# A change to a kernel

A Trainium2 kernel in raw Bass. Each change is traced through the code before it is run; then its result is given, and at the end why.

## The inputs

From the reference program:

~~~python
kernel_name = 'mk_gnn_resnorm_d2_gnn_r32_b1bfe8'
~~~

The reference program's inputs, by name, type and shape:

~~~text
x: float32 [3125, 16]
src: int32 [100000]
dst: int32 [100000]
edge_attr_16: float32 [100000, 16]
L0_gnn_W_msg: float32 [16, 256]
L0_gnn_b_msg: float32 [256]
L0_gnn_W_attn: float32 [16, 256]
L0_gnn_b_attn: float32 [256]
L1_gnn_eps1: float32 []
L1_gnn_w1a: float32 [16, 16]
L1_gnn_b1a: float32 [16]
L1_gnn_w1b: float32 [16, 16]
L1_gnn_b1b: float32 [16]
L1_gnn_eps2: float32 []
L1_gnn_w2a: float32 [16, 16]
L1_gnn_b2a: float32 [16]
L1_gnn_w2b: float32 [16, 16]
L1_gnn_b2b: float32 [16]
~~~

## The kernel

This version passes the check below. Parts that the changes do not touch are left out, as marked.

~~~python
from contextlib import ExitStack
import concourse.bass as bass
from concourse import mybir
F32 = mybir.dt.float32
BF16 = mybir.dt.bfloat16
FP16 = mybir.dt.float16
I32 = mybir.dt.int32
ALU = mybir.AluOpType
ACT = mybir.ActivationFunctionType
AX = mybir.AxisListType
P = 128
N = 3125
E = 100000
F = 16
C = F * F
NT = -(-N // P)
NP = NT * P
G = 8
GROUPS = (E + N * (G - 1)) // G
T = -(-GROUPS // (3 * P)) * 3
S = T * P
ROW = 102
KROWS = 100
SR = 256
SROWS = -(-E // SR)
STEPS = -(-(T + NT) // 4) * 4
WIN = 20
NW = NP // WIN
WG = 16
CW = WIN * NT
EU = 3
UNITS = -(-E // (EU * P))
ET = UNITS * EU
LOOPS = ((E // G) // (3 * P) + 1, T // 3)
JOINS = ((E // G // P + NT + 3) // 4, STEPS // 4)
CH = 3 * P
BIG = 1.0e30
FAR = 3.0e38
FLAG = N
PREP = 8
PP = 125
PC = E // PP // PREP
EPS = 1e-5
EXACT = 256
BLOCKS = [(n0, min(512, NP - n0)) for n0 in range(0, NP, 512)]
NB = len(BLOCKS)
assert GROUPS <= S and PP * PC * PREP == E and NW % WG == 0 and NW * WIN == NP
def ge(eng, sema, value):
    if not isinstance(value, int) or value > 0:
        eng.wait_ge(sema, value)
def program(nc, x, src, dst, ef, w_msg, b_msg, w_att, b_att, gin, out):
    with ExitStack() as ctx:
        def sem(name):
            return ctx.enter_context(nc.semaphore(name))
        def sb(name, shape, dt, at=ctx):
            return at.enter_context(nc.sbuf_tensor(name, shape, dt))
        def dram(name, shape, dt):
            return nc.dram_tensor(name, shape, dt).ap()
        edge_rows = dram("edge_rows", (E + G, ROW), BF16)
        x_table = dram("x_table", (FLAG + N, F), F32)
        dst_rows = dram("dst_rows", (SROWS, SR), I32)
        start_row_d = dram("start_row_d", (NP + 8,), F32)
        g0_row_d = dram("g0_row_d", (NP,), F32)
# ... lines 64 to 70 left out
        bank = [ctx.enter_context(nc.psum_tensor(f"bank{i}", [P, 512], F32)) for i in range(8)]
        turned = bank[4][:, :].bitcast(BF16)
        identf = sb("identf", [P, P], F32)
        identb = sb("identb", [P, P], BF16)
        iotaf = sb("iotaf", [P, P], F32)
        iota_key = sb("iota_key", [P, CW], FP16)
        iota_lo = sb("iota_lo", [P, P], FP16)
        ones_row = sb("ones_row", [1, P], F32)
        w500 = sb("w500", [P, NW], F32)
        wst = sb("wst", [KROWS, 2 * C], BF16)
# ... lines 81 to 84 left out
        win_unit = sb("win_unit", [1, NW + 1], I32)
        kb = sb("kb", [P, ET], F32)
        lo = sb("lo", [P, ET], BF16)
        setup = ExitStack()
        r_a = sb("r_a", [1, NP + 8], F32, setup)
        r_b = sb("r_b", [1, NP], F32, setup)
        r_c = sb("r_c", [1, NP], F32, setup)
        r_g = sb("r_g", [1, NP], F32, setup)
        r_i = sb("r_i", [1, NP], I32, setup)
        ef_in = sb("ef_in", [PP, 2, PC, F], F32, setup)
        resid = sb("resid", [PP, PC, F], F32, setup)
        rows = sb("rows", [PP, 2, PC, ROW], BF16, setup)
        src_i = sb("src_i", [PP, PREP, PC], I32, setup)
        node_id = sb("node_id", [P, NT], F32, setup)
        pads = sb("pads", [P, 512], F32, setup)
        ones_t = sb("ones_t", [PP, N * F // PP], F32, setup)
        pad_end = sb("pad_end", [1, 8], F32, setup)
        pads_i = sb("pads_i", [1, SR], I32, setup)
        found_r = sb("found_r", [P, NT], F32, setup)
# ... lines 104 to 126 left out
        gm = sb("gm", [P, 4, T], F32, tables)
        gid = sb("gid", [P, T], F32, tables)
        estf = sb("estf", [P, T], F32, tables)
        eslot = sb("eslot", [P, T, G], F32, tables)
        wf = sb("wf", [F + 1, 2 * C], F32, tables)
        wh = sb("wh", [F + 1, 3, 2 * C], BF16, tables)
        wflag = sb("wflag", [1, 2 * C], BF16, tables)
# ... lines 134 to 147 left out
        level1 = ExitStack()
        blk = sb("blk", [P, 3, G, ROW], BF16, level1)
        eft = sb("eft", [KROWS, 3, G, P], BF16, level1)
        hb = sb("hb", [P, 3, G, F], F32, level1)
        em = sb("em", [P, 3, G, 2, C], F32, level1)
        mx = sb("mx", [P, 2, C], F32, level1)
        spb = sb("spb", [P, 3, 3 * C], F32, level1)
        estc = sb("estc", [P, 3], I32, level1)
        idxi = sb("idxi", [P, 3, G], I32, level1)
        est_i = sb("est_i", [P, T + 1], I32, level1)
        empty = sb("empty", [P, T * G], I32, level1)
        level1.close()
        scans = ExitStack()
        fence = sb("fence", [P, S + 1], BF16, scans)
# ... lines 162 to 177 left out
        ginx = ExitStack()
# ... lines 179 to 201 left out
        extra = sb("extra", [3 * F, 512], F32, ginx)
        hn = sb("hn", [P, NT, F], F32, ginx)
        hn2 = sb("hn2", [P, NT, F], F32, ginx)
        ginx.close()
        (
            const_ready, pool_step, dve_step, in_x, in_last, in_src, pad_out, last_ready, last_bcast,
            rows_found, search_in, start_ready, start_turned, start_kept, start_out, row_in, row_ready,
            row_out, nm_in, nm_turned, scatter_ready, scattered, table_in, carry_ready, carry_turned,
            carry_scanned, carry_back, owner_ready, owner_out, owner_in, fence_ready, fence_out,
# ... lines 211 to 215 left out
            hot_used, win_ps, win_ev, gin_in, xs_ready, conv_ps, conv_ev, xt_ps, xt_ev, hid_ps, hid_ev, map2,
            lsm_e, lsm_s, lsm_l, y_ready, out_done, zero_ready, x_zero, lo_ready, sq_done, acc_zero,
            tile_hot_ready, step_owners, left_ready, left_or, left_out, left_past, any_ready, any_turned,
            flag_ready, zeros_out, left_in, left_ps, left_kept, sums_out, extra_in, agg_ready
        ) = [sem(n) for n in (
            "const_ready pool_step dve_step in_x in_last in_src pad_out last_ready last_bcast rows_found "
            "search_in start_ready start_turned start_kept start_out row_in row_ready row_out nm_in nm_turned "
            "scatter_ready scattered table_in carry_ready carry_turned carry_scanned carry_back owner_ready "
            "owner_out owner_in fence_ready fence_out owners_turned tables_ready w_in w_split w_out wk_ready "
# ... lines 225 to 228 left out
            "win_ps win_ev gin_in xs_ready conv_ps conv_ev xt_ps xt_ev hid_ps hid_ev map2 lsm_e lsm_s lsm_l "
            "y_ready out_done zero_ready x_zero lo_ready sq_done acc_zero tile_hot_ready step_owners left_ready "
            "left_or left_out left_past any_ready any_turned flag_ready zeros_out left_in left_ps left_kept "
            "sums_out extra_in agg_ready").split()]
        ef_ld = [sem(f"ef_ld{i}") for i in range(2)]
        rows_out = [sem(f"rows_out{i}") for i in range(2)]
        blk_in = [sem(f"blk_in{i}") for i in range(3)]
        h_in = [sem(f"h_in{i}") for i in range(3)]
        spill_out = [sem(f"spill_out{i}") for i in range(3)]
        md_in = [sem(f"md_in{i}") for i in range(4)]
        def loops(eng):
            return eng.value_load(counts[0:1, 0:1], min_val=LOOPS[0] - 3, max_val=LOOPS[1] - 3) + 3
        def joins(eng):
            return eng.value_load(counts[0:1, 1:2], min_val=JOINS[0] - 3, max_val=JOINS[1] - 3) + 3
        def dense_windows(eng):
            return eng.value_load(counts[0:1, 2:3], min_val=0, max_val=NW - 1) + 1
        def window_units(engine, v):
            return nc.values_load_multi_w_load_instructions(win_unit[0:1, bass.ds(WG * v, WG + 1)], [engine], min_val=0,
                                                            max_val=UNITS - 1)[1]
        block = ctx.enter_context(nc.Block())
        @block.sync
        def _(sp):
# ... lines 251 to 255 left out
            sp.dma_start(dst_rows[0:SROWS - 1, :], dst[0:(SROWS - 1) * SR].rearrange("(r c) -> r c", c=SR)).then_inc(pad_out, 16)
            sp.dma_start(dst_rows[SROWS - 1:SROWS, 0:last], dst[(SROWS - 1) * SR:E].rearrange("(a c) -> a c", a=1)).then_inc(pad_out, 16)
            sp.dma_start(dst_rows[SROWS - 1:SROWS, last:SR], pads_i[0:1, 0:SR - last]).then_inc(pad_out, 16)
            sp.dma_start(x_table[0:N, :], x).then_inc(x_out, 16)
            sp.dma_start(x_table[FLAG:FLAG + N, :].rearrange("(p r) f -> p (r f)", p=PP), ones_t[:, :]).then_inc(x_out, 16)
            sp.dma_start(group_table.rearrange("(t p) k -> t (p k)", p=P), pads[0:T, 0:4 * P]).then_inc(x_out, 16)
            sp.dma_start(edge_rows[E:E + G, :].rearrange("(a e) r -> a (e r)", a=1),
                         pads[0:1, 0:G * ROW // 2].bitcast(BF16)).then_inc(x_out, 16)
            sp.wait_ge(start_kept, 1)
            sp.dma_start(start_row_d[0:NP].rearrange("(t p) -> t p", p=P), start_t[:, :]).then_inc(start_out, 16)
            sp.dma_start(start_row_d[NP:NP + 8].rearrange("(a p) -> a p", a=1), pad_end[0:1, :]).then_inc(start_out, 16)
            sp.wait_ge(start_out, 32)
            sp.dma_start(r_a[0:1, :], start_row_d.rearrange("(a p) -> a p", a=1)).then_inc(row_in, 16)
            sp.dma_start(r_b[0:1, :], start_row_d[1:NP + 1].rearrange("(a p) -> a p", a=1)).then_inc(row_in, 16)
            sp.wait_ge(row_ready, 1)
            sp.dma_start(g0_row_d.rearrange("(a p) -> a p", a=1), r_g[0:1, :]).then_inc(row_out, 16)
            sp.dma_start(slot_row_d.rearrange("(a p) -> a p", a=1), r_c[0:1, :]).then_inc(row_out, 16)
            sp.wait_ge(row_out, 32)
            sp.dma_start(nm4[:, 0, :], g0_row_d.rearrange("(t p) -> t p", p=P)).then_inc(nm_in, 16)
            sp.dma_start(nm4[:, 1, :], slot_row_d.rearrange("(t p) -> t p", p=P)).then_inc(nm_in, 16)
            sp.dma_start(nm4[:, 2, :], start_row_d[1:NP + 1].rearrange("(t p) -> t p", p=P)).then_inc(nm_in, 16)
            sp.dma_start(nm4[:, 3, :], start_row_d[0:NP].rearrange("(t p) -> t p", p=P)).then_inc(nm_in, 16)
            sp.wait_ge(scattered, 16 * NT)
            sp.dma_start(gt[:, :, :], group_table.rearrange("(t p) k -> t p k", p=P)).then_inc(table_in, 16)
            sp.wait_ge(owner_ready, 1)
            sp.dma_start(owner_d[1:S + 1].rearrange("(t p) -> t p", p=P), gs[:, 0, :]).then_inc(owner_out, 16)
            sp.dma_start(owner_d[0:1].rearrange("(a p) -> a p", a=1), minus_1[0:1, 0:1]).then_inc(owner_out, 16)
            sp.wait_ge(owner_out, 32)
            sp.dma_start(own_p[:, :], owner_d[0:S].rearrange("(t p) -> t p", p=P)).then_inc(owner_in, 16)
            sp.wait_ge(fence_ready, 1)
            sp.dma_start(fence_d[0:S].rearrange("(t p) -> t p", p=P), fence_r[:, :]).then_inc(fence_out, 16)
            sp.dma_start(fence_d[S:S + 1].rearrange("(a p) -> a p", a=1), fence_end[0:1, 0:1]).then_inc(fence_out, 16)
            def spill(t, b):
                sp.wait_ge(sums_kept, t + 1)
                sp.dma_start(group_sums[bass.ds(t, 1)].rearrange("a p c -> p (a c)"), spb[:, b, :]).then_inc(spill_out[b], 16)
            for t in range(3):
                spill(t, t)
            n3 = loops(sp)
            with sp.Fori(1, n3) as i:
                for b in range(3):
                    spill(3 * i + b, b)
            for b in range(3):
                sp.wait_ge(spill_out[b], 16 * n3)
            sp.wait_ge(fence_out, 32)
            sp.dma_start(fence[:, :], fence_d.rearrange("(a p) -> a p", a=1).to_broadcast([P, S + 1])).then_inc(fence_in, 16)
            sp.wait_ge(scans_ready, 1)
            def load(k, b):
                ge(sp, node_ps, k - 3)
                sp.nop(nofuse=True)
                tile = sp.value_load(step_tile[0:1, bass.ds(k, 1)], min_val=0, max_val=T - 1)
                sp.dma_start(md[:, b, :], group_sums[bass.ds(tile, 1)].rearrange("a p c -> p (a c)")).then_inc(md_in[b], 16)
# ... lines 307 to 354 left out
        def _(pool):
            done = [0]
            def link(ins):
                done[0] += 1
                ins.then_inc(pool_step, 1)
                pool.wait_ge(pool_step, done[0])
            def iota(t, pattern, channel=0):
                link(pool.iota(t, pattern, base=0, channel_multiplier=channel, allow_small_or_imprecise_dtypes=True))
            link(pool.memset(pads[:, :], 0.0))
            link(pool.memset(pad_end[:, :], float(E)))
            link(pool.memset(pads_i[:, :], 2 * NP))
            link(pool.memset(rl_i[:, :], 2 * NP))
            link(pool.memset(ones_row[:, :], 1.0))
            link(pool.memset(ones_t[:, :], 1.0))
            iota(iotaf[:, :], [[1, P]])
            iota(iota_key[:, :], [[1, CW]])
            iota(iota_lo[:, :], [[1, P]])
            iota(node_id[:, :], [[P, NT]], 1)
            iota(w500[:, :], [[CW, NW]])
            for m in (identf, identb):
# ... lines 375 to 377 left out
            pool.sem_inc(const_ready, 4)
            pool.memset(rows[:, :, :, 96:99], 1.0).then_inc(pre_fill, 1)
            pool.memset(rows[:, :, :, 99:100], 0.0).then_inc(pre_fill, 1)
            pool.wait_ge(rows_found, 1)
            pool.wait_ge(pad_out, 48)
            for t in range(NT):
                pool.indirect_dma_start(srow[:, t, :], None, dst_rows,
                                        bass.IndirectOffsetOnAxis(ap=found_i[:, t:t + 1], axis=0)).then_inc(search_in, 16)
            pool.wait_ge(row_ready, 1)
            iota(gid[:, :], [[P, T]], 1)
            iota(eslot[:, :, :], [[0, T], [1, G]])
            iota(kst[:, :], [[1, STEPS]])
            link(pool.memset(wflag[:, 0:C], -BIG / FLAG))
            link(pool.memset(wflag[:, C:2 * C], 0.0))
            link(pool.memset(fence_end[:, :], -BIG))
            link(pool.memset(minus_1[:, :], -1.0))
            link(pool.memset(er[:, 0, :, :], 0))
            link(pool.memset(er[:, 1, :, :], -4 * NP))
            pool.sem_inc(fill_ready, 3)
            pool.wait_ge(scatter_ready, 1)
            pool.wait_ge(x_out, 64)
            for t in range(NT):
                pool.indirect_dma_start(group_table, bass.IndirectOffsetOnAxis(ap=slot_i[:, t:t + 1], axis=0),
                                        pay[:, t, :], None, bounds_check=S - 1, oob_is_err=False).then_inc(scattered, 16)
            pool.wait_ge(tables_ready, 1)
            base = done[0]
            def fetch(t, b):
                ge(pool, rows_turned, t - 2)
                pool.nop(nofuse=True)
                pool.tensor_copy(estc[:, b:b + 1], est_i[:, bass.ds(t, 1)]).then_inc(pool_step, 1)
                pool.wait_ge(pool_step, base + 1 if isinstance(t, int) and t == 0 else base + 2 * t)
                pool.nop(nofuse=True)
                pool.indirect_dma_start(blk[:, b, :, :].rearrange("p g r -> p (g r)"), None, edge_rows,
                                        bass.IndirectOffsetOnAxis(ap=estc[:, b:b + 1], axis=0)).then_inc(blk_in[b], 16)
            def gather(t, b, i):
                pool.wait_ge(blk_in[b], 16 * (i + 1))
                ge(pool, h_in[b], 16 * G * i)
                ge(pool, slot_scored, G * (t - 2))
                pool.nop(nofuse=True)
                srcs = blk[:, b, :, :].rearrange("p g r -> p (g r)").bitcast(I32)\
                    .rearrange("p (g r) -> p g r", g=G)[:, :, KROWS // 2]
                pool.tensor_tensor(idxi[:, b, :], srcs, empty[:, bass.ds(t * G, G)], ALU.add).then_inc(pool_step, 1)
                pool.wait_ge(pool_step, base + 2 * t + 3)
                pool.nop(nofuse=True)
                for j in range(G):
                    pool.indirect_dma_start(hb[:, b, j, :], None, x_table,
                                            bass.IndirectOffsetOnAxis(ap=idxi[:, b, j:j + 1], axis=0)).then_inc(h_in[b], 16)
            n3 = loops(pool)
            n4 = joins(pool)
            fetch(0, 0)
            for t in range(3):
                fetch(t + 1, (t + 1) % 3)
                gather(t, t, 0)
            with pool.Fori(1, n3) as i:
                for b in range(3):
                    fetch(3 * i + b + 1, (b + 1) % 3)
                    gather(3 * i + b, b, i)
            pool.wait_ge(blk_in[0], 16 * n3 + 16)
            pool.nop(nofuse=True)
            pool.wait_ge(fence_in, 16)
            past = -(-(S + 1) * 2 // (8 * C)) + 1
            pool.memset(acc[:, past:NT + 1, :], 0.0).then_inc(acc_zero, 1)
            pool.wait_ge(scans_ready, 1)
            pool.memset(acc[:, 2:past, :], 0.0).then_inc(acc_zero, 1)
            pool.wait_ge(mc_done, 4 * n4)
            pool.nop(nofuse=True)
            pool.memset(x_sb[:, :, :], 0.0).then_inc(x_zero, 1)
        @block.tensor
        def _(pe):
            pe.wait_ge(const_ready, 4)
            pe.wait_ge(last_ready, 1)
# ... lines 449 to 476 left out
            def turn(t, b):
                pe.wait_ge(flag_done, t + 1)
                ge(pe, eft_done, t)
                for j in range(G):
                    mm = pe.transpose(turned[0:KROWS, j * P:(j + 1) * P], blk[:, b, j, 0:KROWS], identb[:, :])
                mm.then_inc(rows_turned, 1)
            def message(t, b, j):
                if j == 0:
                    pe.wait_ge(eft_done, t + 1)
                ge(pe, slot_scored, G * t + j - 3)
                pe.matmul(bank[j % 4][:, :], eft[:, b, j, :], wst[:, :], start=True, stop=True).then_inc(slot_product, 1)
# ... lines 488 to 502 left out
            def step(t, b, before=3, left=3):
                def totals(*slots):
                    for j in slots:
                        if before >= 2:
                            total(t - 2, (b + 1) % 3, j)
                totals(0, 1, 2)
                if before >= 1:
                    turn_max(t - 1, (b + 2) % 3)
                totals(3)
                for j in (4, 5):
                    message(t, b, j)
                totals(4)
                for j in (6, 7):
                    message(t, b, j)
                totals(5)
                if left >= 2:
                    turn(t + 2, (b + 2) % 3)
                totals(6)
                for j in range(4):
                    if left >= 1:
                        message(t + 1, (b + 1) % 3, j)
                totals(7)
# ... lines 525 to 547 left out
            def to_nodes(k, b):
                pe.wait_ge(wmul_done, k + 1)
                ge(pe, node_add, k - 3)
                pe.matmul(bank[4 + b][:, :], own_hot[:, b, :], md[:, b, C:3 * C], start=True, stop=True).then_inc(node_ps, 1)
            def join(k, b, more=True):
                if more:
                    turn_back(k + 2, (b + 2) % 4)
                to_nodes(k, b)
# ... lines 556 to 635 left out
        def _(act):
            ef_v = ef.rearrange("(p c e) f -> p c (e f)", p=PP, c=PREP)
            rows_v = edge_rows[0:E, :].rearrange("(p c e) r -> p c (e r)", p=PP, c=PREP)
            act.dma_start(src_i[:, :, :], src.rearrange("(p c e) -> p c e", p=PP, c=PREP)).then_inc(in_src, 16)
            for c in range(2):
                act.dma_start(ef_in[:, c, :, :].rearrange("p e f -> p (e f)"), ef_v[:, c]).then_inc(ef_ld[c], 16)
            act.wait_ge(pre_fill, 2)
            def raise_rows(c):
                b = c % 2
                act.wait_ge(ef_ld[b], 16 * (c // 2 + 1))
                ge(act, rows_out[b], 16 * (c // 2))
                act.activation(rows[:, b, :, 0:3 * F].rearrange("p e (k f) -> p e k f", k=3),
                               ef_in[:, b, :, :].unsqueeze(2).to_broadcast([PP, PC, 3, F]), ACT.Copy).then_inc(rows_high, 1)
                act.wait_ge(rows_resid, c + 1)
                act.activation(rows[:, b, :, 3 * F:5 * F].rearrange("p e (k f) -> p e k f", k=2),
                               resid[:, :, :].unsqueeze(2).to_broadcast([PP, PC, 2, F]), ACT.Copy).then_inc(rows_mid, 1)
                if c + 2 < PREP:
                    act.wait_ge(rows_high, c + 1)
                    act.dma_start(ef_in[:, b, :, :].rearrange("p e f -> p (e f)"), ef_v[:, c + 2]).then_inc(ef_ld[b], 16)
                act.wait_ge(rows_done, 2 * (c + 1))
                act.dma_start(rows_v[:, c], rows[:, b, :, :].rearrange("p e r -> p (e r)")).then_inc(rows_out[b], 16)
            for c in range(5):
                raise_rows(c)
# ... lines 659 to 678 left out
            def flags(t, b, i):
                act.wait_ge(blk_in[b], 16 * (i + 1))
                act.nop(nofuse=True)
                act.activation(blk[:, b, :, KROWS - 1], empty[:, bass.ds(t * G, G)], ACT.Copy).then_inc(flag_done, 1)
            def keep_turned(t, b):
                act.wait_ge(rows_turned, t + 1)
                ge(act, slot_product, G * (t - 2))
                act.activation(eft[:, b, :, :].rearrange("p g e -> p (g e)"), turned[0:KROWS, :], ACT.Copy).then_inc(eft_done, 1)
            def exps(t, b):
                for q in range(2):
                    act.wait_ge(shifted, 2 * t + q + 1)
                    act.activation(em[:, b, 4 * q:4 * q + 4, 0, :], em[:, b, 4 * q:4 * q + 4, 0, :], ACT.Exp).then_inc(exp_done, 1)
            def keep_max(t, b):
                act.wait_ge(max_turned, t + 1)
                act.nop(nofuse=True)
                act.activation(mt[:, :, bass.ds(t * P, P)], bank[6][:, 0:2 * P].rearrange("p (h g) -> p h g", h=2),
                               ACT.Copy).then_inc(max_kept, 1)
            def keep_sums(t, b, i):
                act.wait_ge(sum_done, t + 1)
                ge(act, spill_out[b], 16 * i)
                act.activation(spb[:, b, C:3 * C], bank[5][:, :], ACT.Copy).then_inc(sums_kept, 1)
            def step(t, b, i, before=3, left=3):
                if left >= 2:
                    keep_turned(t + 2, (b + 2) % 3)
                if before >= 1:
                    keep_max(t - 1, (b + 2) % 3)
                if before >= 2:
                    keep_sums(t - 2, (b + 1) % 3, i - 1 if b < 2 else i)
                exps(t, b)
                if left >= 3:
                    flags(t + 3, b, i + 1)
# ... lines 710 to 732 left out
            def factors(k, b):
                act.wait_ge(sub_done, k + 1)
                act.activation(md[:, b, 0:C], md[:, b, 0:C], ACT.Exp).then_inc(wexp_done, 1)
# ... lines 736 to 747 left out
            act.wait_ge(ln_var, 1)
            act.activation(st2[:, :], st1[:, :], ACT.Sqrt).then_inc(ln_sd, 1)
            act.wait_ge(zero_ready, 1)
            act.sem_inc(lo_ready, 1)
            def keep_counts(w, b):
                act.wait_ge(win_ps, w + 1)
                act.nop(nofuse=True)
                act.activation(cnt[:, :, bass.ds(w * WIN, WIN)],
                               bank[b][:, 0:CW].rearrange("p (n h) -> p h n", h=NT), ACT.Copy).then_inc(win_ev, 1)
# ... lines 757 to 796 left out
        def _(dve):
            done = [0]
            def link(ins):
                done[0] += 1
                ins.then_inc(dve_step, 1)
                dve.wait_ge(dve_step, done[0])
# ... lines 803 to 811 left out
            link(dve.tensor_tensor(less[:, :, 3 * fold:4 * fold], less[:, :, 0:fold], less[:, :, fold:2 * fold], ALU.add))
            link(dve.tensor_reduce(found_r[:, :], less[:, :, 3 * fold:SROWS], AX.X, ALU.add))
            dve.tensor_copy(found_i[:, :], found_r[:, :]).then_inc(rows_found, 1)
            dve.wait_ge(in_src, 16)
            def split_rows(c):
                b = c % 2
                dve.wait_ge(rows_high, c + 1)
                ge(dve, rows_mid, c)
                ge(dve, rows_done, 2 * c)
                dve.tensor_tensor(resid[:, :, :], ef_in[:, b, :, :], rows[:, b, :, 0:F], ALU.subtract).then_inc(rows_resid, 1)
                dve.tensor_copy(rows[:, b, :, :].rearrange("p e r -> p (e r)").bitcast(I32)
                                .rearrange("p (e r) -> p e r", e=PC)[:, :, KROWS // 2], src_i[:, c, :]).then_inc(rows_done, 1)
                dve.wait_ge(rows_mid, c + 1)
                dve.tensor_tensor(rows[:, b, :, 5 * F:6 * F], resid[:, :, :], rows[:, b, :, 3 * F:4 * F],
                                  ALU.subtract).then_inc(rows_done, 1)
# ... lines 827 to 925 left out
            link(dve.memset(est_i[:, T:T + 1], 0))
            link(dve.tensor_scalar(est_i[:, 0:T], estf[:, :], float(E), None, ALU.min))
            link(dve.tensor_tensor(eslot[:, :, :], eslot[:, :, :], estf[:, :].unsqueeze(2).to_broadcast([P, T, G]), ALU.add))
            link(dve.tensor_tensor(eslot[:, :, :], eslot[:, :, :], gm[:, 2, :].unsqueeze(2).to_broadcast([P, T, G]), ALU.is_ge))
            link(dve.tensor_scalar(empty[:, :], eslot[:, :, :].rearrange("p t g -> p (t g)"), float(FLAG), None, ALU.mult))
            dve.wait_ge(step_owners, 1)
            link(dve.tensor_copy(step_own[:, :], bank[6][:, 0:STEPS]))
            link(dve.tensor_tensor(step_own[:, :], bank[6][:, 2 * STEPS:3 * STEPS], step_own[:, :], ALU.subtract))
# ... lines 934 to 949 left out
            def score(t, b, j):
                dve.wait_ge(slot_product, G * t + j + 1)
                dve.tensor_tensor(em[:, b, j, :, :].rearrange("p a (i o) -> p a i o", i=F),
                                  bank[j % 4][:, :].rearrange("p (a i o) -> p a i o", a=2, i=F),
                                  hb[:, b, j, :].unsqueeze(1).unsqueeze(3).to_broadcast([P, 2, F, F]),
                                  ALU.mult).then_inc(slot_scored, 1)
            def weigh(t, b, q):
                dve.wait_ge(exp_done, 2 * t + q + 1)
                dve.tensor_tensor(em[:, b, 4 * q:4 * q + 4, 1, :], em[:, b, 4 * q:4 * q + 4, 1, :],
                                  em[:, b, 4 * q:4 * q + 4, 0, :], ALU.mult).then_inc(weighed, 1)
            def step(t, b, i, before=3):
                dve.wait_ge(h_in[b], 16 * G * (i + 1))
                ge(dve, sum_done, t - 2)
                for j in range(5):
                    score(t, b, j)
                dve.wait_ge(slot_scored, G * t + 4)
                dve.tensor_tensor(mx[:, :, :], em[:, b, 0:2, 0, :], em[:, b, 2:4, 0, :], ALU.max).then_inc(max_taken, 1)
                for q in range(2):
                    for j in ((5, 6), (7,))[q]:
                        score(t, b, j)
                    if q == 1 and before >= 1:
                        weigh(t - 1, (b + 2) % 3, 0)
                    dve.wait_ge(slot_scored, G * t + 6 + 2 * q)
                    dve.wait_ge(max_taken, 4 * t + q + 1)
                    dve.tensor_tensor(mx[:, :, :], mx[:, :, :], em[:, b, 4 + 2 * q:6 + 2 * q, 0, :], ALU.max).then_inc(max_taken, 1)
                if before >= 1:
                    weigh(t - 1, (b + 2) % 3, 1)
                dve.wait_ge(max_taken, 4 * t + 3)
                ge(dve, max_turned, t - 2)
                ge(dve, spill_out[b], 16 * i)
                dve.tensor_tensor(spb[:, b, 0:C], mx[:, 0, :], mx[:, 1, :], ALU.max).then_inc(max_taken, 1)
                dve.wait_ge(max_taken, 4 * t + 4)
                for q in range(2):
                    dve.tensor_tensor(em[:, b, 4 * q:4 * q + 4, 0, :], em[:, b, 4 * q:4 * q + 4, 0, :],
                                      spb[:, b, 0:C].unsqueeze(1).to_broadcast([P, 4, C]), ALU.subtract).then_inc(shifted, 1)
# ... lines 985 to 1017 left out
            def scale(k, b):
                dve.wait_ge(wexp_done, k + 1)
                dve.wait_ge(own_done, k + 1)
                sums = md[:, b, C:3 * C].rearrange("p (a c) -> p a c", a=2)
                dve.tensor_tensor(sums, sums, md[:, b, 0:C].unsqueeze(1).to_broadcast([P, 2, C]), ALU.mult).then_inc(wmul_done, 1)
# ... lines 1023 to 1082 left out
            dve.sem_inc(left_out, 16)
            dve.sem_inc(left_or, 1)
            hw = dense_windows(dve)
            def keep_left(w, b):
                with dve.If(w < hw):
                    dve.wait_ge(win_ev, w + 1)
                    dve.wait_ge(left_out, w * 16 + 16)
                    dve.wait_ge(left_or, w + 1)
                    dve.nop(nofuse=True)
                    dve.tensor_tensor(left[:, :].rearrange("p (n h) -> p n h", h=NT),
                                      bank[b][:, 0:CW].rearrange("p (n h) -> p n h", h=NT),
                                      cnt[:, :, bass.ds(w * WIN, WIN)].rearrange("p h n -> p n h"), ALU.subtract).then_inc(left_ready, 1)
                    dve.wait_ge(left_ready, w + 1)
                    dve.scalar_tensor_tensor(out=left_any[:, :], in0=left[:, :], scalar=0.0, in1=left_any[:, :],
                                             op0=ALU.not_equal, op1=ALU.max).then_inc(left_or, 1)
                dve.sem_inc(left_past, 1)
# ... lines 1099 to 1166 left out
def kernel(**inputs):
# ... lines 1168 to 1172 left out
    for name, value in inputs.items():
# ... lines 1174 to 1177 left out
        a[name] = nc.dram_tensor(f"in_{name}", v.shape, mybir.dt.from_np(v.dtype), kind="ExternalInput").ap()
    out = nc.dram_tensor("out_0", (N, F), F32, kind="ExternalOutput").ap()
# ... lines 1180 to 1185 left out
~~~

## The check

Each version is built for the chip and then run in the instruction-level simulator with its race detector on. The run must end, and the outputs must be finite and agree with the reference within bounds. A version can fail by a data race, a semaphore race, a deadlock, NaN or inf, wrong values, a read of memory that it has not written, or a refusal by the build. The simulator fills memory that was never written with NaN and refuses most reads of bytes that still belong to an earlier tile.

## Change 1, to the kernel above

~~~diff
--- before.py
+++ after.py
@@ -19,7 +19,7 @@
 GROUPS = (E + N * (G - 1)) // G
 T = -(-GROUPS // (3 * P)) * 3
 S = T * P
-ROW = 102
+ROW = 100
 KROWS = 100
 SR = 256
 SROWS = -(-E // SR)
@@ -36,7 +36,12 @@
 CH = 3 * P
 BIG = 1.0e30
 FAR = 3.0e38
-FLAG = N
+HBLK = G * P
+NBLK = -(-E // HBLK)
+HST = 3
+HCH = 7
+HPRE = 19
+HSTEPS = 96
 PREP = 8
 PP = 125
 PC = E // PP // PREP
@@ -44,7 +49,7 @@
 EXACT = 256
 BLOCKS = [(n0, min(512, NP - n0)) for n0 in range(0, NP, 512)]
 NB = len(BLOCKS)
-assert GROUPS <= S and PP * PC * PREP == E and NW % WG == 0 and NW * WIN == NP
+assert NBLK <= HSTEPS + 2 and HSTEPS <= 3 * LOOPS[0] and GROUPS <= S and PP * PC * PREP == E and NW % WG == 0 and NW * WIN == NP
 def ge(eng, sema, value):
     if not isinstance(value, int) or value > 0:
         eng.wait_ge(sema, value)
@@ -57,7 +62,7 @@
         def dram(name, shape, dt):
             return nc.dram_tensor(name, shape, dt).ap()
         edge_rows = dram("edge_rows", (E + G, ROW), BF16)
-        x_table = dram("x_table", (FLAG + N, F), F32)
+        h_rows = dram("h_rows", (NBLK * HBLK, F), F32)
         dst_rows = dram("dst_rows", (SROWS, SR), I32)
         start_row_d = dram("start_row_d", (NP + 8,), F32)
         g0_row_d = dram("g0_row_d", (NP,), F32)
@@ -73,8 +78,6 @@
         identf = sb("identf", [P, P], F32)
         identb = sb("identb", [P, P], BF16)
         iotaf = sb("iotaf", [P, P], F32)
-        iota_key = sb("iota_key", [P, CW], FP16)
-        iota_lo = sb("iota_lo", [P, P], FP16)
         ones_row = sb("ones_row", [1, P], F32)
         w500 = sb("w500", [P, NW], F32)
         wst = sb("wst", [KROWS, 2 * C], BF16)
@@ -85,6 +88,8 @@
         win_unit = sb("win_unit", [1, NW + 1], I32)
         kb = sb("kb", [P, ET], F32)
         lo = sb("lo", [P, ET], BF16)
+        src_ring = sb("src_ring", [P, 2, HCH, G], I32)
+        h_stage = sb("h_stage", [P, HST, G, F], F32)
         setup = ExitStack()
         r_a = sb("r_a", [1, NP + 8], F32, setup)
         r_b = sb("r_b", [1, NP], F32, setup)
@@ -94,10 +99,8 @@
         ef_in = sb("ef_in", [PP, 2, PC, F], F32, setup)
         resid = sb("resid", [PP, PC, F], F32, setup)
         rows = sb("rows", [PP, 2, PC, ROW], BF16, setup)
-        src_i = sb("src_i", [PP, PREP, PC], I32, setup)
         node_id = sb("node_id", [P, NT], F32, setup)
         pads = sb("pads", [P, 512], F32, setup)
-        ones_t = sb("ones_t", [PP, N * F // PP], F32, setup)
         pad_end = sb("pad_end", [1, 8], F32, setup)
         pads_i = sb("pads_i", [1, SR], I32, setup)
         found_r = sb("found_r", [P, NT], F32, setup)
@@ -153,9 +156,9 @@
         mx = sb("mx", [P, 2, C], F32, level1)
         spb = sb("spb", [P, 3, 3 * C], F32, level1)
         estc = sb("estc", [P, 3], I32, level1)
-        idxi = sb("idxi", [P, 3, G], I32, level1)
         est_i = sb("est_i", [P, T + 1], I32, level1)
-        empty = sb("empty", [P, T * G], I32, level1)
+        real = sb("real", [P, T * G], BF16, level1)
+        empty = sb("empty", [P, T * G], BF16, level1)
         level1.close()
         scans = ExitStack()
         fence = sb("fence", [P, S + 1], BF16, scans)
@@ -202,9 +205,11 @@
         extra = sb("extra", [3 * F, 512], F32, ginx)
         hn = sb("hn", [P, NT, F], F32, ginx)
         hn2 = sb("hn2", [P, NT, F], F32, ginx)
+        iota_key = sb("iota_key", [P, CW], FP16, ginx)
+        iota_lo = sb("iota_lo", [P, P], FP16, ginx)
         ginx.close()
         (
-            const_ready, pool_step, dve_step, in_x, in_last, in_src, pad_out, last_ready, last_bcast,
+            const_ready, pool_step, dve_step, in_x, in_last, pad_out, last_ready, last_bcast,
             rows_found, search_in, start_ready, start_turned, start_kept, start_out, row_in, row_ready,
             row_out, nm_in, nm_turned, scatter_ready, scattered, table_in, carry_ready, carry_turned,
             carry_scanned, carry_back, owner_ready, owner_out, owner_in, fence_ready, fence_out,
@@ -216,9 +221,9 @@
             hot_used, win_ps, win_ev, gin_in, xs_ready, conv_ps, conv_ev, xt_ps, xt_ev, hid_ps, hid_ev, map2,
             lsm_e, lsm_s, lsm_l, y_ready, out_done, zero_ready, x_zero, lo_ready, sq_done, acc_zero,
             tile_hot_ready, step_owners, left_ready, left_or, left_out, left_past, any_ready, any_turned,
-            flag_ready, zeros_out, left_in, left_ps, left_kept, sums_out, extra_in, agg_ready
+            flag_ready, zeros_out, left_in, left_ps, left_kept, sums_out, extra_in, agg_ready, h_masked, h_ready, iotas_ready
         ) = [sem(n) for n in (
-            "const_ready pool_step dve_step in_x in_last in_src pad_out last_ready last_bcast rows_found "
+            "const_ready pool_step dve_step in_x in_last pad_out last_ready last_bcast rows_found "
             "search_in start_ready start_turned start_kept start_out row_in row_ready row_out nm_in nm_turned "
             "scatter_ready scattered table_in carry_ready carry_turned carry_scanned carry_back owner_ready "
             "owner_out owner_in fence_ready fence_out owners_turned tables_ready w_in w_split w_out wk_ready "
@@ -229,13 +234,25 @@
             "win_ps win_ev gin_in xs_ready conv_ps conv_ev xt_ps xt_ev hid_ps hid_ev map2 lsm_e lsm_s lsm_l "
             "y_ready out_done zero_ready x_zero lo_ready sq_done acc_zero tile_hot_ready step_owners left_ready "
             "left_or left_out left_past any_ready any_turned flag_ready zeros_out left_in left_ps left_kept "
-            "sums_out extra_in agg_ready").split()]
+            "sums_out extra_in agg_ready h_masked h_ready iotas_ready").split()]
         ef_ld = [sem(f"ef_ld{i}") for i in range(2)]
         rows_out = [sem(f"rows_out{i}") for i in range(2)]
         blk_in = [sem(f"blk_in{i}") for i in range(3)]
         h_in = [sem(f"h_in{i}") for i in range(3)]
         spill_out = [sem(f"spill_out{i}") for i in range(3)]
         md_in = [sem(f"md_in{i}") for i in range(4)]
+        src_ld = [sem(f"src_ld{i}") for i in range(2)]
+        h_got = [sem(f"h_got{i}") for i in range(HST)]
+        h_out = [sem(f"h_out{i}") for i in range(HST)]
+        def blocks_by(t):
+            return min(NBLK, HPRE + 5 * t // 6)
+        def load_src(eng, c):
+            n = min(HCH, E // HBLK - c * HCH)
+            part = src[c * HCH * HBLK:(c * HCH + n) * HBLK].rearrange("(c p j) -> p c j", p=P, j=G)
+            eng.dma_start(src_ring[:, c % 2, 0:n, :], part).then_inc(src_ld[c % 2], 16)
+            if n < HCH:
+                rest = E - (c * HCH + n) * HBLK
+                eng.dma_start(src_ring[0:rest // G, c % 2, n, :], src[E - rest:E].rearrange("(p j) -> p j", j=G)).then_inc(src_ld[c % 2], 16)
         def loops(eng):
             return eng.value_load(counts[0:1, 0:1], min_val=LOOPS[0] - 3, max_val=LOOPS[1] - 3) + 3
         def joins(eng):
@@ -256,17 +273,26 @@
             sp.dma_start(dst_rows[0:SROWS - 1, :], dst[0:(SROWS - 1) * SR].rearrange("(r c) -> r c", c=SR)).then_inc(pad_out, 16)
             sp.dma_start(dst_rows[SROWS - 1:SROWS, 0:last], dst[(SROWS - 1) * SR:E].rearrange("(a c) -> a c", a=1)).then_inc(pad_out, 16)
             sp.dma_start(dst_rows[SROWS - 1:SROWS, last:SR], pads_i[0:1, 0:SR - last]).then_inc(pad_out, 16)
-            sp.dma_start(x_table[0:N, :], x).then_inc(x_out, 16)
-            sp.dma_start(x_table[FLAG:FLAG + N, :].rearrange("(p r) f -> p (r f)", p=PP), ones_t[:, :]).then_inc(x_out, 16)
             sp.dma_start(group_table.rearrange("(t p) k -> t (p k)", p=P), pads[0:T, 0:4 * P]).then_inc(x_out, 16)
             sp.dma_start(edge_rows[E:E + G, :].rearrange("(a e) r -> a (e r)", a=1),
                          pads[0:1, 0:G * ROW // 2].bitcast(BF16)).then_inc(x_out, 16)
+            def keep_h(n):
+                sp.wait_ge(h_got[n % HST], 16 * G * (n // HST + 1))
+                sp.dma_start(h_rows[n * HBLK:(n + 1) * HBLK, :].rearrange("(p j) f -> p (j f)", p=P),
+                             h_stage[:, n % HST, :, :].rearrange("p j f -> p (j f)")).then_inc(h_out[n % HST], 16)
+                if n % HCH == HCH - 1 and n // HCH + 2 < NBLK // HCH:
+                    load_src(sp, n // HCH + 2)
+            for n in range(5):
+                keep_h(n)
             sp.wait_ge(start_kept, 1)
             sp.dma_start(start_row_d[0:NP].rearrange("(t p) -> t p", p=P), start_t[:, :]).then_inc(start_out, 16)
             sp.dma_start(start_row_d[NP:NP + 8].rearrange("(a p) -> a p", a=1), pad_end[0:1, :]).then_inc(start_out, 16)
+            keep_h(5)
             sp.wait_ge(start_out, 32)
             sp.dma_start(r_a[0:1, :], start_row_d.rearrange("(a p) -> a p", a=1)).then_inc(row_in, 16)
             sp.dma_start(r_b[0:1, :], start_row_d[1:NP + 1].rearrange("(a p) -> a p", a=1)).then_inc(row_in, 16)
+            for n in range(6, 10):
+                keep_h(n)
             sp.wait_ge(row_ready, 1)
             sp.dma_start(g0_row_d.rearrange("(a p) -> a p", a=1), r_g[0:1, :]).then_inc(row_out, 16)
             sp.dma_start(slot_row_d.rearrange("(a p) -> a p", a=1), r_c[0:1, :]).then_inc(row_out, 16)
@@ -275,23 +301,33 @@
             sp.dma_start(nm4[:, 1, :], slot_row_d.rearrange("(t p) -> t p", p=P)).then_inc(nm_in, 16)
             sp.dma_start(nm4[:, 2, :], start_row_d[1:NP + 1].rearrange("(t p) -> t p", p=P)).then_inc(nm_in, 16)
             sp.dma_start(nm4[:, 3, :], start_row_d[0:NP].rearrange("(t p) -> t p", p=P)).then_inc(nm_in, 16)
+            for n in range(10, 12):
+                keep_h(n)
             sp.wait_ge(scattered, 16 * NT)
             sp.dma_start(gt[:, :, :], group_table.rearrange("(t p) k -> t p k", p=P)).then_inc(table_in, 16)
+            for n in range(12, 14):
+                keep_h(n)
             sp.wait_ge(owner_ready, 1)
             sp.dma_start(owner_d[1:S + 1].rearrange("(t p) -> t p", p=P), gs[:, 0, :]).then_inc(owner_out, 16)
             sp.dma_start(owner_d[0:1].rearrange("(a p) -> a p", a=1), minus_1[0:1, 0:1]).then_inc(owner_out, 16)
             sp.wait_ge(owner_out, 32)
             sp.dma_start(own_p[:, :], owner_d[0:S].rearrange("(t p) -> t p", p=P)).then_inc(owner_in, 16)
+            keep_h(14)
             sp.wait_ge(fence_ready, 1)
             sp.dma_start(fence_d[0:S].rearrange("(t p) -> t p", p=P), fence_r[:, :]).then_inc(fence_out, 16)
             sp.dma_start(fence_d[S:S + 1].rearrange("(a p) -> a p", a=1), fence_end[0:1, 0:1]).then_inc(fence_out, 16)
             def spill(t, b):
                 sp.wait_ge(sums_kept, t + 1)
                 sp.dma_start(group_sums[bass.ds(t, 1)].rearrange("a p c -> p (a c)"), spb[:, b, :]).then_inc(spill_out[b], 16)
-            for t in range(3):
-                spill(t, t)
+            for n in range(15, HPRE):
+                keep_h(n)
+            for t in range(HSTEPS):
+                for n in range(blocks_by(t), blocks_by(t + 1)):
+                    keep_h(n)
+                if t >= 3:
+                    spill(t - 3, t % 3)
             n3 = loops(sp)
-            with sp.Fori(1, n3) as i:
+            with sp.Fori(HSTEPS // 3 - 1, n3) as i:
                 for b in range(3):
                     spill(3 * i + b, b)
             for b in range(3):
@@ -365,10 +401,7 @@
             link(pool.memset(pads_i[:, :], 2 * NP))
             link(pool.memset(rl_i[:, :], 2 * NP))
             link(pool.memset(ones_row[:, :], 1.0))
-            link(pool.memset(ones_t[:, :], 1.0))
             iota(iotaf[:, :], [[1, P]])
-            iota(iota_key[:, :], [[1, CW]])
-            iota(iota_lo[:, :], [[1, P]])
             iota(node_id[:, :], [[P, NT]], 1)
             iota(w500[:, :], [[CW, NW]])
             for m in (identf, identb):
@@ -378,61 +411,86 @@
             pool.sem_inc(const_ready, 4)
             pool.memset(rows[:, :, :, 96:99], 1.0).then_inc(pre_fill, 1)
             pool.memset(rows[:, :, :, 99:100], 0.0).then_inc(pre_fill, 1)
+            def collect(n):
+                k, c = n % HST, n // HCH
+                if n % HCH == 0:
+                    pool.wait_ge(src_ld[c % 2], 16 * (c // 2 + 1) if (c + 1) * HCH * HBLK <= E else 16 * (c // 2 + 2))
+                ge(pool, h_out[k], 16 * (n // HST))
+                for j in range(G):
+                    pool.indirect_dma_start(h_stage[:, k, j, :], None, x,
+                                            bass.IndirectOffsetOnAxis(ap=src_ring[:, c % 2, n % HCH, j:j + 1], axis=0)).then_inc(h_got[k], 16)
+            for n in range(3):
+                collect(n)
             pool.wait_ge(rows_found, 1)
             pool.wait_ge(pad_out, 48)
             for t in range(NT):
                 pool.indirect_dma_start(srow[:, t, :], None, dst_rows,
                                         bass.IndirectOffsetOnAxis(ap=found_i[:, t:t + 1], axis=0)).then_inc(search_in, 16)
+            for n in range(3, 11):
+                collect(n)
             pool.wait_ge(row_ready, 1)
             iota(gid[:, :], [[P, T]], 1)
             iota(eslot[:, :, :], [[0, T], [1, G]])
             iota(kst[:, :], [[1, STEPS]])
-            link(pool.memset(wflag[:, 0:C], -BIG / FLAG))
+            link(pool.memset(wflag[:, 0:C], -BIG))
             link(pool.memset(wflag[:, C:2 * C], 0.0))
             link(pool.memset(fence_end[:, :], -BIG))
             link(pool.memset(minus_1[:, :], -1.0))
             link(pool.memset(er[:, 0, :, :], 0))
             link(pool.memset(er[:, 1, :, :], -4 * NP))
             pool.sem_inc(fill_ready, 3)
+            collect(11)
             pool.wait_ge(scatter_ready, 1)
-            pool.wait_ge(x_out, 64)
+            pool.wait_ge(x_out, 32)
             for t in range(NT):
                 pool.indirect_dma_start(group_table, bass.IndirectOffsetOnAxis(ap=slot_i[:, t:t + 1], axis=0),
                                         pay[:, t, :], None, bounds_check=S - 1, oob_is_err=False).then_inc(scattered, 16)
+            for n in range(12, HPRE):
+                collect(n)
             pool.wait_ge(tables_ready, 1)
             base = done[0]
-            def fetch(t, b):
+            def fetch(t, b, index, rows):
                 ge(pool, rows_turned, t - 2)
                 pool.nop(nofuse=True)
-                pool.tensor_copy(estc[:, b:b + 1], est_i[:, bass.ds(t, 1)]).then_inc(pool_step, 1)
-                pool.wait_ge(pool_step, base + 1 if isinstance(t, int) and t == 0 else base + 2 * t)
-                pool.nop(nofuse=True)
                 pool.indirect_dma_start(blk[:, b, :, :].rearrange("p g r -> p (g r)"), None, edge_rows,
-                                        bass.IndirectOffsetOnAxis(ap=estc[:, b:b + 1], axis=0)).then_inc(blk_in[b], 16)
-            def gather(t, b, i):
-                pool.wait_ge(blk_in[b], 16 * (i + 1))
-                ge(pool, h_in[b], 16 * G * i)
+                                        bass.IndirectOffsetOnAxis(ap=index, axis=0)).then_inc(blk_in[b], 16)
                 ge(pool, slot_scored, G * (t - 2))
                 pool.nop(nofuse=True)
-                srcs = blk[:, b, :, :].rearrange("p g r -> p (g r)").bitcast(I32)\
-                    .rearrange("p (g r) -> p g r", g=G)[:, :, KROWS // 2]
-                pool.tensor_tensor(idxi[:, b, :], srcs, empty[:, bass.ds(t * G, G)], ALU.add).then_inc(pool_step, 1)
-                pool.wait_ge(pool_step, base + 2 * t + 3)
+                pool.indirect_dma_start(hb[:, b, :, :].rearrange("p g f -> p (g f)"), None, h_rows[0:rows, :],
+                                        bass.IndirectOffsetOnAxis(ap=index, axis=0)).then_inc(h_in[b], 16)
+            def fetch_early(t):
+                if t < NBLK:
+                    pool.wait_ge(h_out[t % HST], 16 * (t // HST + 1))
+                fetch(t, t % 3, est_i[:, t:t + 1], HBLK * (t + 1 if t < NBLK - 2 else NBLK))
+            def fetch_late(t, b):
+                pool.tensor_copy(estc[:, b:b + 1], est_i[:, bass.ds(t, 1)]).then_inc(pool_step, 1)
+                pool.wait_ge(pool_step, base + t - HSTEPS)
                 pool.nop(nofuse=True)
-                for j in range(G):
-                    pool.indirect_dma_start(hb[:, b, j, :], None, x_table,
-                                            bass.IndirectOffsetOnAxis(ap=idxi[:, b, j:j + 1], axis=0)).then_inc(h_in[b], 16)
+                fetch(t, b, estc[:, b:b + 1], HBLK * NBLK)
+            def raise_empty(t, b, i):
+                pool.wait_ge(h_in[b], 16 * (i + 1))
+                pool.nop(nofuse=True)
+                pool.tensor_tensor(hb[:, b, :, :], hb[:, b, :, :],
+                                   real[:, bass.ds(t * G, G)].unsqueeze(2).to_broadcast([P, G, F]), ALU.mult).then_inc(h_masked, 1)
+                pool.wait_ge(h_masked, t + 1)
+                pool.nop(nofuse=True)
+                pool.tensor_tensor(hb[:, b, :, :], hb[:, b, :, :],
+                                   empty[:, bass.ds(t * G, G)].unsqueeze(2).to_broadcast([P, G, F]), ALU.add).then_inc(h_ready, 1)
+            fetch_early(0)
+            for t in range(HSTEPS):
+                fetch_early(t + 1)
+                raise_empty(t, t % 3, t // 3)
+                for n in range(blocks_by(t), blocks_by(t + 1)):
+                    collect(n)
             n3 = loops(pool)
             n4 = joins(pool)
-            fetch(0, 0)
-            for t in range(3):
-                fetch(t + 1, (t + 1) % 3)
-                gather(t, t, 0)
-            with pool.Fori(1, n3) as i:
+            pool.wait_ge(h_out[(NBLK - 1) % HST], 16 * ((NBLK - 1) // HST + 1))
+            with pool.Fori(HSTEPS // 3, n3) as i:
                 for b in range(3):
-                    fetch(3 * i + b + 1, (b + 1) % 3)
-                    gather(3 * i + b, b, i)
+                    fetch_late(3 * i + b + 1, (b + 1) % 3)
+                    raise_empty(3 * i + b, b, i)
             pool.wait_ge(blk_in[0], 16 * n3 + 16)
+            pool.wait_ge(h_in[0], 16 * n3 + 16)
             pool.nop(nofuse=True)
             pool.wait_ge(fence_in, 16)
             past = -(-(S + 1) * 2 // (8 * C)) + 1
@@ -442,6 +500,9 @@
             pool.wait_ge(mc_done, 4 * n4)
             pool.nop(nofuse=True)
             pool.memset(x_sb[:, :, :], 0.0).then_inc(x_zero, 1)
+            pool.wait_ge(x1_ready, 1)
+            pool.iota(iota_key[:, :], [[1, CW]], base=0, channel_multiplier=0, allow_small_or_imprecise_dtypes=True).then_inc(iotas_ready, 1)
+            pool.iota(iota_lo[:, :], [[1, P]], base=0, channel_multiplier=0, allow_small_or_imprecise_dtypes=True).then_inc(iotas_ready, 1)
         @block.tensor
         def _(pe):
             pe.wait_ge(const_ready, 4)
@@ -636,7 +697,8 @@
         def _(act):
             ef_v = ef.rearrange("(p c e) f -> p c (e f)", p=PP, c=PREP)
             rows_v = edge_rows[0:E, :].rearrange("(p c e) r -> p c (e r)", p=PP, c=PREP)
-            act.dma_start(src_i[:, :, :], src.rearrange("(p c e) -> p c e", p=PP, c=PREP)).then_inc(in_src, 16)
+            for c in range(2):
+                load_src(act, c)
             for c in range(2):
                 act.dma_start(ef_in[:, c, :, :].rearrange("p e f -> p (e f)"), ef_v[:, c]).then_inc(ef_ld[c], 16)
             act.wait_ge(pre_fill, 2)
@@ -652,7 +714,7 @@
                 if c + 2 < PREP:
                     act.wait_ge(rows_high, c + 1)
                     act.dma_start(ef_in[:, b, :, :].rearrange("p e f -> p (e f)"), ef_v[:, c + 2]).then_inc(ef_ld[b], 16)
-                act.wait_ge(rows_done, 2 * (c + 1))
+                act.wait_ge(rows_done, c + 1)
                 act.dma_start(rows_v[:, c], rows[:, b, :, :].rearrange("p e r -> p (e r)")).then_inc(rows_out[b], 16)
             for c in range(5):
                 raise_rows(c)
@@ -748,6 +810,7 @@
             act.wait_ge(ln_var, 1)
             act.activation(st2[:, :], st1[:, :], ACT.Sqrt).then_inc(ln_sd, 1)
             act.wait_ge(zero_ready, 1)
+            act.wait_ge(iotas_ready, 2)
             act.sem_inc(lo_ready, 1)
             def keep_counts(w, b):
                 act.wait_ge(win_ps, w + 1)
@@ -812,15 +875,12 @@
             link(dve.tensor_tensor(less[:, :, 3 * fold:4 * fold], less[:, :, 0:fold], less[:, :, fold:2 * fold], ALU.add))
             link(dve.tensor_reduce(found_r[:, :], less[:, :, 3 * fold:SROWS], AX.X, ALU.add))
             dve.tensor_copy(found_i[:, :], found_r[:, :]).then_inc(rows_found, 1)
-            dve.wait_ge(in_src, 16)
             def split_rows(c):
                 b = c % 2
                 dve.wait_ge(rows_high, c + 1)
                 ge(dve, rows_mid, c)
-                ge(dve, rows_done, 2 * c)
+                ge(dve, rows_done, c)
                 dve.tensor_tensor(resid[:, :, :], ef_in[:, b, :, :], rows[:, b, :, 0:F], ALU.subtract).then_inc(rows_resid, 1)
-                dve.tensor_copy(rows[:, b, :, :].rearrange("p e r -> p (e r)").bitcast(I32)
-                                .rearrange("p (e r) -> p e r", e=PC)[:, :, KROWS // 2], src_i[:, c, :]).then_inc(rows_done, 1)
                 dve.wait_ge(rows_mid, c + 1)
                 dve.tensor_tensor(rows[:, b, :, 5 * F:6 * F], resid[:, :, :], rows[:, b, :, 3 * F:4 * F],
                                   ALU.subtract).then_inc(rows_done, 1)
@@ -926,8 +986,9 @@
             link(dve.memset(est_i[:, T:T + 1], 0))
             link(dve.tensor_scalar(est_i[:, 0:T], estf[:, :], float(E), None, ALU.min))
             link(dve.tensor_tensor(eslot[:, :, :], eslot[:, :, :], estf[:, :].unsqueeze(2).to_broadcast([P, T, G]), ALU.add))
-            link(dve.tensor_tensor(eslot[:, :, :], eslot[:, :, :], gm[:, 2, :].unsqueeze(2).to_broadcast([P, T, G]), ALU.is_ge))
-            link(dve.tensor_scalar(empty[:, :], eslot[:, :, :].rearrange("p t g -> p (t g)"), float(FLAG), None, ALU.mult))
+            link(dve.tensor_tensor(eslot[:, :, :], eslot[:, :, :], gm[:, 2, :].unsqueeze(2).to_broadcast([P, T, G]), ALU.is_lt))
+            link(dve.tensor_copy(real[:, :], eslot[:, :, :].rearrange("p t g -> p (t g)")))
+            link(dve.tensor_scalar(empty[:, :], real[:, :], -1.0, 1.0, ALU.mult, ALU.add))
             dve.wait_ge(step_owners, 1)
             link(dve.tensor_copy(step_own[:, :], bank[6][:, 0:STEPS]))
             link(dve.tensor_tensor(step_own[:, :], bank[6][:, 2 * STEPS:3 * STEPS], step_own[:, :], ALU.subtract))
@@ -958,7 +1019,7 @@
                 dve.tensor_tensor(em[:, b, 4 * q:4 * q + 4, 1, :], em[:, b, 4 * q:4 * q + 4, 1, :],
                                   em[:, b, 4 * q:4 * q + 4, 0, :], ALU.mult).then_inc(weighed, 1)
             def step(t, b, i, before=3):
-                dve.wait_ge(h_in[b], 16 * G * (i + 1))
+                dve.wait_ge(h_ready, t + 1)
                 ge(dve, sum_done, t - 2)
                 for j in range(5):
                     score(t, b, j)
@@ -1083,6 +1144,7 @@
             dve.sem_inc(left_out, 16)
             dve.sem_inc(left_or, 1)
             hw = dense_windows(dve)
+            dve.wait_ge(iotas_ready, 2)
             def keep_left(w, b):
                 with dve.If(w < hw):
                     dve.wait_ge(win_ev, w + 1)
~~~

### Trace

1. Hunks in order.
- Constants: `ROW` becomes 100, `FLAG` goes, `HBLK`, `NBLK`, `HST`, `HCH`, `HPRE`, `HSTEPS` arrive.
- DRAM: `x_table` becomes `h_rows`.
- SBUF: `iota_key` and `iota_lo` move into `ginx`; `src_ring`, `h_stage`, `real` are new; `src_i`, `ones_t`, `idxi` go; `empty` becomes BF16.
- Semaphores: `in_src` goes; `h_masked`, `h_ready`, `iotas_ready`, `src_ld`, `h_got`, `h_out` arrive.
- Sync: `keep_h` stores and peeled spills. Pool: `collect`, `fetch_early`, `fetch_late`, `raise_empty`, late iotas.
- Scalar: source loads, `rows_done` counts, a wait on `iotas_ready`. Vector: one `rows_done` per chunk, `real` and `empty`, waits on `h_ready` and `iotas_ready`.

2. Constants. NT = 25, GROUPS = 15234, T = 120, S = 15360, LOOPS = (33, 40), NBLK = 98. The assert asks 98 <= 98 and 96 <= 99, both true. `blocks_by(0)` = 19, `blocks_by(94)` = 97, `blocks_by(95)` = 98 and `blocks_by(96)` = 98. Blocks 0 to 18 are collected in the preamble and 19 to 97 in the loop, each once, with the same ranges on sync and pool.

3. Source ring. Chunk c uses half c % 2. Chunk 13 has n = 6 full blocks, and rest = 100000 - 99328 = 672 fills 84 partitions of the seventh. Are partitions 84 to 127 unwritten? Chunk 11 filled all seven blocks of that half, so old valid indices remain. The wait for chunk 13 is 16 * (6 + 2) = 128: six earlier loads give 96 and its two give 32. Half reuse follows `keep_h(n)` with n % 7 = 6, which sync reaches after waiting on `h_got` for every block of that chunk. No index is overwritten early.

4. Stage ring. `collect(n)` waits `h_out[k]` at 16 * (n // 3), so store n - 3 has landed. `keep_h(n)` waits all 128 counts of its eight gathers. A later gather on that semaphore cannot start before the store it follows, so no wait is filled by foreign increments. Each semaphore's full count is awaited, as the Trainium skill's DMA page requires.

5. Preamble deadlock? Sync keeps 0 to 4 before `start_kept`; pool's collects 3 and 4 need only `rows_found`, `pad_out` and stores 0 and 1. Collect 8 needs store 5, after `start_kept`, for which the searches are already issued. Collect 10 needs store 7, before sync's `row_ready` wait. Collect 11 needs store 8; sync's keeps 10 and 11 follow. Collect 17 needs store 14, after `owner_out`; collect 18 needs store 15, after `fence_ready`. No printed line makes those depend on a later pool instruction. `x_out` now has two DMAs, and pool waits 32.

6. Loop deadlock? In pool trip t, `fetch_early(t + 1)` waits tile t - 2 turned and scored, whose rows were raised two trips earlier. Sync trip t stores its blocks and then spills t - 3. At t = 93 block 96 is stored after `spill(89)`; pool needs it at t = 95. Tile 89's sums come in step 91 of the tensor and scalar queues, using blocks fetched by then. Block supply stays ahead: at t = 94 block 95 is needed and 97 are already collected. The bodies of `total` and `turn_max` are left out; nothing printed closes a cycle.

7. Row bounds. Assuming packed groups, a start of slot g is at most 8g, so tile t reads at most through row 1024 * t + 1016 + 8 = 1024 * (t + 1). The slice of `HBLK * (t + 1)` rows just holds this. Unused slots start at 12500 at the earliest, in tile 97, where the source is all 100352 rows and E + 8 = 100008 fits. Block 97's tail rows hold finite gathers by step 3.

8. Tile 96 is special: `HBLK * (t + 1 if t < NBLK - 2 else NBLK)` gives 98 blocks, while the wait is `h_out[0]` at 528, block 96 only. Store 97 is issued from sync's t = 94 and nothing orders its completion before this gather. Is that a race? By step 7 the rows addressed end at 97 * 1024, so the bytes fetched are disjoint from block 97. Only the declared operand overlaps. A detector that charges an indirect read with its whole source would object. The 25 scatters into `group_table` also share one declared operand with no waits between them, and that code passes; this favours actual rows but may reflect their common queue. On bytes there is no conflict; the point remains the largest risk.

9. `hb` and `blk` reuse. The `hb` DMA waits `slot_scored` at 8 * (t - 2), tile t - 3 finished; `blk` waits that tile's turn. `raise_empty` waits `h_in`, then `h_masked` at t + 1 between its two in-place operations, and vector waits `h_ready`. Empty slots get h * 0 + 1 = 1, as the old ones rows gave. The flag becomes 1 times -BIG instead of FLAG times -BIG / FLAG. The operands are SBUF, legal for pool, and finite, so the multiplication makes no NaN.

10. `estc` reuse: `fetch_late(t)` overwrites the index before its own `rows_turned` wait, and pool no longer waits `blk_in` per tile. Can tile t - 3's `blk` gather still be reading it? `fetch` for t - 1 waited tile t - 4 scored. Those products follow `turn(t - 3)` in tensor order, which waited `flag_done`, set after `blk_in` of t - 3. The `hb` gather was awaited in `raise_empty(t - 3)`. Both readers are finished. The step count is base + 1 at t = 97, which matches.

11. Tails. Sync's loop from 31 spills tile 93 onward after peeled spills 0 to 92. Pool's loop from 32 raises tile 96 onward. The surplus fetch of tile 3 * n3 is awaited on both `blk_in[0]` and `h_in[0]` at 16 * n3 + 16; `est_i` has a column T for it.

12. Row preparation: `resid` is reused after `rows_done` c, one increment per chunk, and the row DMA waits c + 1, after the last split write. Pads give 8 * 100 / 2 = 400 of 512 words. Any hidden wait on the old count is in lines left out.

13. Iotas: pool writes them after `x1_ready`; scalar gates `lo_ready` and vector waits before the left path. The uses in `windows` are left out and are not guessed at. Net always-live growth is 1984 - 1256 = 728 bytes; the full space total cannot be formed.

14. Weighing: counts, ring reuse and values all close. The riskiest new access is tile 96's wide source beside store 97; the line that limits it is `pool.wait_ge(h_out[t % HST], 16 * (t // HST + 1))` with the row bound of step 7. If anything fails first, it should be a reported data race there. The forecast is a narrow pass.

Verdict before the run: it passes the check (chance of passing: 57 in 100).

### Result

The version failed with a data race.

~~~text
RaceCondition: Single-core race (core 0)
WRITE(fence) without proper synchronization with prior op WRITE(blk) that updates blk_in0 to 608, but this WRITE only waited on blk_in0 >= 592. Both are SDMA packets (numbered per (queue, engine) ring, over the whole run, in the order their producers registered them): prior is packets on SWDGE queue 0 (qPoolDynamic) engines 0,1,2,3,4,5,6,7,8,9,10,11,12,13,14,15 (#1056 on engine 0); current is packets on HWDGE queue of SP (qSPDynamicHW) engines 0,1,2,3,4,5,6,7,8,9,10,11,12,13,14,15 (#244 on engine 0): different DMA queues, and nothing but a waited semaphore orders packets across queues. Remedy: [cut]
Prior Instruction I-5302 :  PL DMACopy out=[dt.bfloat16@blk_set:[[2400, 128], [1, 800]]] in=[dt.bfloat16@edge_rows_set:[[100, 100008], [1, 100]], dt.int32@estc_set:[[3, 128], [1, 1]], R[Pool_last_index_5300]] queue=qPoolDynamic mode=Copy oob_is_err=True cce_op=AluOpType.bypass single_packet=False ant_dge_precooked=False  update:S[blk_in0]+=16
Current Instruction I-530 :  SP DMACopy wait:S[fence_out]>=32 out=[dt.bfloat16@fence_set:[[15361, 128], [1, 15361]]] in=[dt.bfloat16@fence_d_set:[[0, 128], [1, 15361]]] queue=qSPDynamicHW mode=Copy oob_is_err=True cce_op=AluOpType.bypass single_packet=False ant_dge_precooked=True  update:S[fence_in]+=16
~~~

## Trying a fix

The message sets SP's `fence` load against Pool's surplus fetch into `blk`. Count 608 = 16 * 38 gives n3 = 37 and tile 111; the load had inherited only 592, tile 108. The remedy is cut. Pool waits 16 * n3 + 16 only after its last `h_ready`, so SP's chain through `spill_out` misses it. Before, tile 110's eight `hb` gathers followed that `blk` fetch on Pool's queue, so their awaited `h_in` increments likely carried its completion. The change put `h_rows` reads beside `blk` fetches, one tile earlier. The surplus `hb` write is exposed too: `blk`, `eft` and `hb` take 4800 + 6144 + 1536 bytes, inside `fence`'s 30722. A repair must await both surplus DMAs before the last `h_ready`; waits on SP alone might miss other engines reusing `level1`, including `estc`.

~~~diff
--- before.py
+++ after.py
@@ -489,4 +489,6 @@
                 for b in range(3):
                     fetch_late(3 * i + b + 1, (b + 1) % 3)
+                    pool.wait_ge(blk_in[(b + 1) % 3], 16 * (i + (b + 4) // 3))
+                    pool.wait_ge(h_in[(b + 1) % 3], 16 * (i + (b + 4) // 3))
                     raise_empty(3 * i + b, b, i)
             pool.wait_ge(blk_in[0], 16 * n3 + 16)
~~~

At the last trip b = 2 and i = n3 - 1, so both new waits ask 16 * (n3 + 1) = 608 on index 0. Every consumer of the last `h_ready`, and through the spills SP, inherits both writes and the `estc` reads. The awaited DMAs are already issued, so no cycle arises; counts for b = 0 and 1 are 16 * (i + 1). No space is added. The late iotas and left-out uses of reused memory remain the risk of a hidden second fault. Chance of passing: 77 in 100.

The patched version passed the check.

The pass confirms that awaiting the surplus fetch before the last `h_ready` closes the reported race; the patched version was not run on a chip. No run tested the `h_in` wait alone. The patch adds more order than needed: every late trip now awaits the next tile's two fetches before raising the current one, which gives up that overlap, though only the last trip needs it. Two waits on sync before the `fence` DMA would cover `fence`; that other engines need cover too, on which the "must" of the try rests, is a guess at left-out lines.

## Why change 1 failed

The message states the deciding rule, that only a waited semaphore orders packets across queues. The Trainium skill's DMA page agrees that the completion semaphore is the ordering a kernel author has. Before the change, cover likely came from that page's other rule: a semaphore increment lands only after every earlier write from the same SDMA engine, and on SWDGE all 16 engines post one. A chip has the same hole: a late packet would overwrite `fence`. Whether a packet comes that late on a chip was not run.

The trace in hindsight. Step 11 went wrong. It closed on "The surplus fetch of tile 3 * n3 is awaited on both `blk_in[0]` and `h_in[0]`" without asking which engine waits and which engine next writes those bytes. Sync's printed lines, from the `spill_out` waits to the `fence` DMA, contain no wait that covers it. Nor did the step ask what the removed gathers had ordered: `raise_empty` issues no DMA.

Step 8 ranked tile 96's wide source as the largest risk, and step 14 repeated it and forecast a pass; neither weighed the reuse of `blk`'s bytes by `fence`, where the race was. The patched version keeps tile 96's lines, so the check does not object to them.

To carry over. When a change moves or removes DMAs or waits after a prefetch, check that whatever next writes the reused bytes is ordered after the prefetch. One cover is a wait for its full count, or for the full count of a later DMA of the same queue whose increments follow it on every engine it used, made by the writer itself or inherited through a semaphore raised after such a wait. A wait on the issuing engine does not order another engine's DMA unless that engine then awaits something raised after it.
